# A change to a kernel

A Trainium2 kernel in raw Bass. Each change is traced through the code before it is run; then its result is given, and at the end why.

## The inputs

From the reference program:

~~~python
kernel_name = 'mk_pixart_resid_d1_seqx_r4_2f8f26'
~~~

The reference program's inputs, by name, type and shape:

~~~text
x: float32 [2, 1024, 256]
ctx_1024: float32 [2, 154, 256]
condB_tau: float32 [2]
fside_BxS2_0: float32 [2, 154]
L0_xcond_Wq: float32 [256, 256]
L0_xcond_bq: float32 [256]
L0_xcond_Wk: float32 [256, 256]
L0_xcond_bk: float32 [256]
L0_xcond_Wv: float32 [256, 256]
L0_xcond_bv: float32 [256]
L0_xcond_Wo: float32 [256, 256]
L0_xcond_bo: float32 [256]
L0_ffn_router_w: float32 [256, 8]
L0_ffn_router_b: float32 [8]
L0_ffn_w1: float32 [8, 256, 2048]
L0_ffn_b1: float32 [8, 2048]
L0_ffn_w2: float32 [8, 1024, 256]
L0_ffn_b2: float32 [8, 256]
~~~

## The kernel

This version passes the check below. Parts that the changes do not touch are left out, as marked.

~~~python
from contextlib import ExitStack
import numpy as np
import concourse.bass as bass
from concourse import mybir
ALU = mybir.AluOpType
ACT = mybir.ActivationFunctionType
AX_X = mybir.AxisListType.X
F32 = mybir.dt.float32
BF16 = mybir.dt.bfloat16
I32 = mybir.dt.int32
U32 = mybir.dt.uint32
P = 128
BATCH, SEQ, DIM = 2, 1024, 256
HEADS, HDIM = 16, 16
CTX = 154
CTX_PAD = 160
HEAD_ROWS = 128
REST = CTX - HEAD_ROWS
EXPERTS, HIDDEN = 8, 1024
EPS = 1e-5
SCALE = HDIM ** -0.5
TOKENS = BATCH * SEQ
TILES = TOKENS // P
CHUNK = 512
CHUNKS = TOKENS // CHUNK
TPC = CHUNK // P
KD = DIM // P
GROUPS = HEADS // 4
SLOT_TILES = TOKENS // P + EXPERTS - 1
QUARTERS = 4
HQ = HIDDEN // QUARTERS
KH = HQ // P
HIDDEN_BLOCKS = 2 * KH
BANK = 512
Q_PARTS = (0, 0, 1, 1, 0, 2)
K_PARTS = (0, 1, 0, 1, 2, 0)
SPLIT = len(Q_PARTS) * HDIM
STACK = SPLIT + 3
STACK_T = STACK + 3
HEADS_PER_BANK = BANK // CTX
SCORE_BANKS = -(-HEADS // HEADS_PER_BANK)
UNITS_PER_GROUP = 5
UNITS = GROUPS * UNITS_PER_GROUP
EXPERT_W = KD * 2 * HQ + KH * DIM
EARLY_EXPERTS = 2
MAX_AT = 0
UNIT_AT = 5
OUT_PERIOD = 4
TURN_O, NORMALISE, TURN_ON, COPY_ON, PROJECT, RESIDUAL, NORM2, TURN_X2, COPY_X2, ROUTE, LOGITS = 2, 3, 4, 5, 5, 6, 8, 10, 11, 11, 12
Q_AT = {2: (0, 3), 3: (0, 14)}
PROBS = 6
WARM_UPS = 24
GATHERS = 4
RING = 3
def constants():
    p = np.arange(P)
    parts = {
        "ident": np.eye(P),
        "upper": (p[:, None] < p[None, :]) * 1.0,
        "slot_in_tile": np.tile(p, (P, 1)),
        "first_expert": np.tile(EXPERTS - np.arange(EXPERTS), (P, 1)),
        "tile_starts": np.tile(np.arange(TILES) * P, (P, 1)),
        "slot_tile": np.tile(np.arange(SLOT_TILES), (P, 1)),
        "tile_of_token": np.tile(np.arange(TILES), (P, 1)),
        "row": p[:, None],
        "one8": np.ones((P, EXPERTS)),
        "spare_row": TOKENS + np.stack([np.tile(p[:, None], (1, SLOT_TILES)),
                                        P * np.arange(SLOT_TILES)[None, :] + p[:, None]], axis=1).reshape(P, -1),
        "carry": np.tile((np.arange(EXPERTS * TILES) % TILES > 0) * 1.0, (P, 1)),
        "rest_rows": ((p[:, None] // 32 == np.arange(4)[None, :]) & (p[:, None] % 32 < REST)) * 1.0,
    }
    at, spans = 0, {}
# ... lines 73 to 76 left out
CONSTANTS, SPANS = constants()
def build(nc, x, ctx_t, tau, delta, wq, bq, wk, bk, wv, bv, wo, bo, rw, rb, weights, b1, b2, const, ones, minus_ones, out,
          q_parts, k_parts, d_parts, rows):
    ctx = ExitStack()
    early = ExitStack()
    with ctx:
        def sb(name, shape, dt=F32, stack=ctx):
            return stack.enter_context(nc.sbuf_tensor(name, shape, dt))
        def bank(name):
            return ctx.enter_context(nc.psum_tensor(name, [P, BANK], F32))
        def sem(name):
            return ctx.enter_context(nc.semaphore(name))
        consts = sb("consts", [P, CONSTANTS.shape[1]])
        slot_row = sb("slot_row", [P, 2, SLOT_TILES], U32)
        tile_expert = sb("tile_expert", [1, SLOT_TILES], I32)
        def const_of(name):
            return consts[:, SPANS[name][0]:SPANS[name][1]]
        ident = const_of("ident")
# ... lines 95 to 119 left out
        x2n_t = sb("x2n_t", [P, TPC, KD, P], stack=early)
        bo_sb = sb("bo_sb", [P, DIM], stack=early)
        wo_sb = sb("wo_sb", [P, KD, DIM], stack=early)
        rw_sb = sb("rw_sb", [P, KD, EXPERTS], stack=early)
        rb_sb = sb("rb_sb", [P, EXPERTS], stack=early)
# ... lines 125 to 131 left out
        rstd1 = sb("rstd1", [P, TILES], stack=early)
        stats2 = sb("stats2", [P, TILES, 6], stack=early)
        mv2 = sb("mv2", [P, TILES, 2], stack=early)
        var2 = sb("var2", [P, TILES], stack=early)
        rstd2 = sb("rstd2", [P, TILES], stack=early)
        warm = sb("warm", [P, CHUNK], BF16, early)
        minus_half = sb("minus_half", [P, TPC], stack=early)
        logits = sb("logits", [P, TILES, EXPERTS], stack=early)
        upper_b = sb("upper_b", [P, P], BF16, early)
        ones_b = sb("ones_b", [P, P], BF16, early)
        setup = early.enter_context(ExitStack())
        v_tmp = sb("v_tmp", [P, BATCH, 2, DIM], stack=setup)
        ctx_sb = sb("ctx_sb", [P, KD, BATCH, CTX_PAD], stack=setup)
        k_full = sb("k_full", [P, BATCH, KD, CTX_PAD], stack=setup)
        k_rest = sb("k_rest", [P, BATCH, KD, CTX_PAD], stack=setup)
        k_split = sb("k_split", [P, BATCH, KD, 3, CTX_PAD], BF16, setup)
        delta_sb = sb("delta_sb", [BATCH, CTX], stack=setup)
        delta_rest = sb("delta_rest", [BATCH, CTX], stack=setup)
        delta_split = sb("delta_split", [BATCH, 3, CTX], BF16, setup)
# ... lines 151 to 163 left out
        slot_tile_of = sb("slot_tile_of", [P, TILES], stack=early)
        slot_lane = sb("slot_lane", [P, TILES], stack=early)
        passed = sb("passed", [P, TILES, SLOT_TILES], stack=early)
        lane_hot = sb("lane_hot", [P, TILES, P], BF16, early)
        tile_hot = sb("tile_hot", [P, TILES, 3, SLOT_TILES], BF16, early)
# ... lines 169 to 228 left out
        on_ready = sem("on_ready")
# ... lines 230 to 245 left out
        x2_done = sem("x2_done")
# ... lines 247 to 249 left out
        x2t_copied = sem("x2t_copied")
        logits_ready = sem("logits_ready")
        logits_done = sem("logits_done")
        onehot_done = sem("onehot_done")
        count_ready = sem("count_ready")
        hots_done = sem("hots_done")
# ... lines 256 to 268 left out
        def stack_slot(c):
            return (c + 2) % 3
        def out_ps(t):
            n = t % TPC if t >= TILES - TPC else 0
            return (work_ps, score_ps, st_ps, o_ps)[n]
        def slot_used(sem_of, engine, n, j):
            if j < RING:
                back = j + SLOT_TILES - max(i for i in range(SLOT_TILES) if i % RING == j)
            else:
                back = RING
            if not isinstance(n, int) or n >= back:
                engine.wait_ge(sem_of, n - back + 1)
        STEPS = SCORE_BANKS * TPC
        SCHEDULE = [(c, i) for c in range(-1, CHUNKS) for i in range(STEPS)] + [(CHUNKS, 0), (CHUNKS, 1)]
        def due(c, i, step):
            chunk, n = divmod(STEPS * (c - 1) + i - step, STEPS)
            return [TPC * chunk + n // OUT_PERIOD] if 0 <= chunk < CHUNKS - 1 and n in range(0, TPC * OUT_PERIOD, OUT_PERIOD) else []
        def unit_due(c, i, lag):
            chunk, unit = divmod(STEPS * c + i - UNIT_AT - lag, STEPS)
            return [(chunk, unit)] if 0 <= chunk < CHUNKS and unit < UNITS else []
        def q_due(c, i, step):
            return [chunk for chunk, at in Q_AT.items() if (c, i) == (at[0], at[1] + step)]
        @block.sync
        def _(sp):
# ... lines 293 to 302 left out
            sp.dma_start(wv_sb[:, :, :], wv.rearrange("(k p) n -> p k n", p=P)).then_inc(s_v_inputs, 16)
            sp.dma_start(bv_sb[:, :], bv.rearrange("(o n) -> o n", o=1).to_broadcast([P, DIM])).then_inc(s_v_inputs, 16)
            for c in range(1, CHUNKS):
                sp.dma_start(x_sb[:, TPC * c:TPC * (c + 1), :],
                             x[CHUNK * c:CHUNK * (c + 1), :].rearrange("(t p) d -> p t d", p=P)).then_inc(s_x[c], 16)
            sp.dma_start(wo_sb[:, :, :], wo.rearrange("(k p) n -> p k n", p=P)).then_inc(s_out_weights, 16)
            sp.dma_start(bo_sb[:, :], bo.rearrange("(o n) -> o n", o=1).to_broadcast([P, DIM])).then_inc(s_out_weights, 16)
            sp.dma_start(rw_sb[:, :, :], rw.rearrange("(k p) n -> p k n", p=P)).then_inc(s_out_weights, 16)
            sp.dma_start(rb_sb[:, :], rb.rearrange("(o n) -> o n", o=1).to_broadcast([P, EXPERTS])).then_inc(s_out_weights, 16)
            sp.dma_start(b1_sb[:, :, :], b1.rearrange("p (e m) -> p e m", m=HIDDEN_BLOCKS)).then_inc(s_biases, 16)
            for n in range(3):
# ... lines 314 to 318 left out
            def store_q(c):
                sp.wait_ge(q_low, c + 1)
                sp.dma_start(q_parts[c].rearrange("(m p) w s -> p m (w s)", p=P),
                             q_split[:, :, :, :].rearrange("p m w s -> p m (w s)")).then_inc(q_stored, 16)
            def load_q(c):
                sp.wait_ge(q_stored, 16 * (c + 1))
                if c >= 3:
                    sp.wait_ge(st_ready, UNITS * (c - 2))
                for n, part in enumerate(Q_PARTS):
                    src = q_parts[c][:, part, :].rearrange("(h d) s -> d h s", d=HDIM)
                    sp.dma_start(q_stack[HDIM * n:HDIM * (n + 1), stack_slot(c), :, :], src).then_inc(q_loaded[c], 16)
            def store_k(b):
                sp.wait_ge(k_split_done, b + 1)
                sp.dma_start(k_parts[b].rearrange("(m p) w s -> p m (w s)", p=P),
                             k_split[:, b, :, :, :].rearrange("p m w s -> p m (w s)")).then_inc(k_stored[b], 16)
            def load_k(b):
                src = d_parts[b].rearrange("w (o s) -> w o s", o=1).to_broadcast([3, HEADS, CTX])
                sp.dma_start(k_stack[SPLIT:STACK, b, :, 0:CTX], src).then_inc(k_loaded[b], 16)
                sp.wait_ge(k_stored[b], 16)
                for n, part in enumerate(K_PARTS):
                    src = k_parts[b][:, part, 0:CTX].rearrange("(h d) s -> d h s", d=HDIM)
                    sp.dma_start(k_stack[HDIM * n:HDIM * (n + 1), b, :, 0:CTX], src).then_inc(k_loaded[b], 16)
            def store_rows(t):
                sp.wait_ge(ln2_done, t + 1)
                sp.dma_start(rows[P * t:P * (t + 1), :], row_buf[:, t % TPC, :]).then_inc(rows_stored[t % TPC], 16)
            def load_experts(q, first, last):
                for e in range(first, last):
                    sp.dma_start(w_sb[:, (q % 2) * EXPERTS + e, :], weights[q, :, e, :]).then_inc(s_quarter[q], 16)
# ... lines 347 to 359 left out
            for c in range(-1, CHUNKS):
# ... lines 361 to 366 left out
                if c == CHUNKS - 1:
                    sp.wait_ge(st_ready, UNITS * c)
                    sp.wait_ge(max_loaded, 3 * 16 * CHUNKS)
                    load_experts(0, EARLY_EXPERTS, EXPERTS - 1)
                if c >= 1:
                    for t in range(TPC):
                        store_rows(TPC * (c - 1) + t)
            sp.wait_ge(st_ready, UNITS * CHUNKS)
            load_experts(0, EXPERTS - 1, EXPERTS)
            for t in range(TILES - TPC, TILES):
                store_rows(t)
            sp.wait_ge(pv_done, UNITS * CHUNKS)
            sp.dma_start(b2_sb[:, :, :].rearrange("p e n -> p (e n)"),
                         b2.rearrange("(o n) -> o n", o=1).to_broadcast([P, EXPERTS * DIM])).then_inc(s_biases, 16)
            for q in range(QUARTERS):
                if q == 1:
# ... lines 383 to 392 left out
        def _(pool):
# ... lines 394 to 398 left out
            def power(var, rstd, mv, t0, n, signal):
                pool.tensor_scalar(var[:, t0:t0 + n], mv[:, t0:t0 + n, 1], EPS, None, ALU.add).then_inc(pool_step, 1)
                count[0] += 1
                pool.wait_ge(pool_step, count[0])
                pool.tensor_tensor(rstd[:, t0:t0 + n], var[:, t0:t0 + n], minus_half[:, 0:n],
                                   ALU.pow).then_inc(signal, 1)
            count = [0]
            def power1(c):
                pool.wait_ge(ln1_stats, c + 1)
                if c == 0:
                    pool.wait_ge(pool_ready, 2)
                power(var1, rstd1, mv1, TPC * c, TPC, rstd1_done)
            def add_bo(c):
                pool.wait_ge(ln1_done, c + 1)
                if c == 0:
                    pool.wait_ge(s_out_weights, 64)
                at = x_sb[:, TPC * c:TPC * (c + 1), :]
                pool.tensor_tensor(at, at, bo_sb[:, :].rearrange("p (o n) -> p o n", o=1).to_broadcast([P, TPC, DIM]),
                                   ALU.add).then_inc(x_biased, 1)
            def power2(t):
                pool.wait_ge(ln2_stats, t + 1)
                power(var2, rstd2, mv2, t, 1, rstd2_done)
# ... lines 421 to 427 left out
            for b in range(BATCH):
                pool.wait_ge(v_copied, 2 * b + 1)
                pool.tensor_tensor(v_main[:, b, :, 0:HDIM], v_tmp[:, b, 0, :].rearrange("p (h d) -> p h d", d=HDIM),
                                   bv_sb[:, :].rearrange("p (h d) -> p h d", d=HDIM), ALU.add).then_inc(v_done, 1)
                pool.wait_ge(v_copied, 2 * b + 2)
                pool.tensor_tensor(v_tmp[:, b, 1, :], v_tmp[:, b, 1, :], bv_sb[:, :], ALU.add).then_inc(v_biased, 1)
                pool.wait_ge(v_biased, b + 1)
                pool.tensor_tensor(v_rest[:, b, :, :, 0:HDIM],
                                   v_tmp[:, b, 1, :].rearrange("p (g j d) -> p g j d", g=GROUPS, j=4), wide,
                                   ALU.mult).then_inc(v_done, 1)
                pool.tensor_copy(v_rest[:, b, :, :, HDIM],
                                 mask.rearrange("p (o j) -> p o j", o=1).to_broadcast([P, GROUPS, 4])).then_inc(v_done, 1)
            pool.memset(v_main[:, :, :, HDIM:HDIM + 1], 1.0).then_inc(v_done, 1)
            for c, i in SCHEDULE:
# ... lines 442 to 455 left out
            for n in range(TPC):
                pool.wait_ge(rows_stored[n], 16 * CHUNKS)
            def gather(j):
                if j >= GATHERS:
                    pool.wait_ge(xin_ready, j - GATHERS + 1)
                    pool.wait_ge(y_started, j - GATHERS + 1)
                pool.indirect_dma_start(slot_in[:, j % GATHERS, :], None, rows,
                                        bass.IndirectOffsetOnAxis(slot_row[:, 0, j:j + 1], 0)).then_inc(gathered[j % GATHERS], 16)
# ... lines 464 to 466 left out
            for j in range(SLOT_TILES):
                expert = pool.value_load(tile_expert[0:1, j:j + 1], min_val=0, max_val=EXPERTS - 1)
                pool.wait_ge(gathered[j % GATHERS], 16 * (j // GATHERS + 1))
                pool.tensor_tensor(y_acc[:, j, :], slot_in[:, j % GATHERS, DIM:2 * DIM],
                                   b2_sb[:, bass.ds(expert, 1), :].rearrange("p o n -> p (o n)"),
                                   ALU.add).then_inc(y_started, 1)
                if j + GATHERS < SLOT_TILES:
                    gather(j + GATHERS)
            for j in range(SLOT_TILES):
                pool.wait_ge(y_added, SLOT_TILES * (QUARTERS - 1) + j + 1)
                pool.indirect_dma_start(out, bass.IndirectOffsetOnAxis(slot_row[:, 1, j:j + 1], 0), y_acc[:, j, :],
                                        None).then_inc(s_out, 16)
            pool.wait_ge(s_out, 16 * SLOT_TILES)
        @block.tensor
        def _(pe):
# ... lines 482 to 485 left out
            def turn_x(c):
                pe.wait_ge(ln1_done, c + 1)
                if c >= 1:
                    pe.wait_ge(q_rest_done, KD * c)
                if c >= 2:
                    pe.wait_ge(mt_copied, 1)
                for k in range(KD):
                    for t in range(TPC):
                        ins = pe.transpose(work_ps[k][:, P * t:P * (t + 1)], xn[:, c % 2, t, P * k:P * (k + 1)], ident)
                    ins.then_inc(xt_ready, 1)
            def project_q(c):
                pe.wait_ge(xt_copied, KD * (c + 1))
                if c == 0:
                    pe.wait_ge(s_q_weights, 32)
                for m in range(KD):
                    for k in range(KD):
                        ins = pe.matmul(work_ps[m][:, :], wq_sb[:, k, P * m:P * (m + 1)], xn_t[:, k, :],
                                        start=(k == 0), stop=(k == KD - 1))
                    ins.then_inc(q_ready, 1)
            def scores(c, i):
                n = STEPS * c + i
                if n == 0:
                    pe.wait_ge(pool_ready, 5)
                    pe.wait_ge(ones_loaded, 64)
                    pe.wait_ge(k_split_done, 1)
                if i == 0 and c in (0, 2):
                    pe.wait_ge(k_loaded[c // 2], 16 * (len(K_PARTS) + 1))
                if i == 0:
# ... lines 514 to 517 left out
                for h in range(first, min(first + HEADS_PER_BANK, HEADS)):
                    at = CTX * (h - first)
                    ins = pe.matmul(score_ps[n % 2][:, at:at + CTX], q_stack[0:STACK, stack_slot(c), h, P * t:P * (t + 1)],
                                    k_stack[0:STACK, c // 2, h, 0:CTX], start=True, stop=True)
                ins.then_inc(score_ready, 1)
            def turn_max(c):
                pe.wait_ge(max_parts, c + 1)
                pe.wait_ge(ident_ready, 1)
                if c >= 2:
                    pe.wait_ge(logits_done, TPC * (c - 1))
                pe.wait_ge(q_rest_done, KD * (CHUNKS if c >= 1 else 2))
                turned = work_ps[1][0:3 * HEADS, 0:CHUNK // 2].bitcast(BF16)
                for t in range(TPC):
                    ins = pe.transpose(turned[:, P * t:P * (t + 1)],
                                       max_split[:, t, :, :].rearrange("p w h -> p (w h)"), ident_b)
                ins.then_inc(mt_ready, 1)
            def scores_t(c, u):
                n = UNITS * c + u
                if n == 0:
# ... lines 537 to 551 left out
            def values_rest(c, g):
                group = GROUPS * c + g
                pe.wait_ge(probs_ready, UNITS_PER_GROUP * group + 1)
                if group >= 2:
                    pe.wait_ge(o_copied, group - 1)
                pe.matmul(o_ps[group % 2][:, :], v_rest[:, c // 2, g, :, :].rearrange("p j n -> p (j n)"),
                          probs[:, UNITS_PER_GROUP * group % PROBS, :], start=True, stop=False,
                          skip_group_check=True).then_inc(pv_done, 1)
            def values(c, g):
                group = GROUPS * c + g
                n = UNITS_PER_GROUP * group + 1
                pe.wait_ge(probs_ready, n + 4)
                for j in range(4):
                    pe.matmul(o_ps[group % 2][32 * j:32 * j + 32, :], v_main[:, c // 2, 4 * g + j, :],
                              probs[:, (n + j) % PROBS, :], start=False, stop=True,
                              skip_group_check=True).then_inc(pv_done, 1)
            def turn_o(t):
                c = t // TPC
                pe.wait_ge(o_copied, GROUPS * (c + 1))
                if 1 <= t <= TILES - TPC:
                    pe.wait_ge(x2_done, t)
                if c == CHUNKS - 1:
                    pe.wait_ge(max_done, STEPS * CHUNKS)
                    pe.wait_ge(probs_ready, UNITS * CHUNKS)
                pe.wait_ge(q_rest_done, KD * CHUNKS)
                for g in range(GROUPS):
                    ins = pe.transpose(out_ps(t)[0][:, P * g:P * (g + 1)],
                                       attn_t[:, c % 2, g, P * (t % TPC):P * (t % TPC + 1)], ident)
                ins.then_inc(o_turned, 1)
            def turn_on(t):
                pe.wait_ge(on_ready, t + 1)
                if t >= TPC and t % TPC == 0:
                    pe.wait_ge(logits_done, t)
                elif t % TPC >= 2 and t < TILES - TPC:
                    pe.wait_ge(logits_done, t - 1)
                pe.wait_ge(mt_copied, min(t // TPC + 2, CHUNKS))
                for k in range(KD):
                    ins = pe.transpose(out_ps(t)[1][:, P * k:P * (k + 1)], attn[:, t % TPC, P * k:P * (k + 1)], ident)
                ins.then_inc(on_turned, 1)
            def project_out(t):
                pe.wait_ge(on_copied, t + 1)
                if t == 0:
                    pe.wait_ge(s_out_weights, 64)
                for k in range(KD):
                    ins = pe.matmul(out_ps(t)[0][:, 0:DIM], attn_nt[:, t % TPC, k, :], wo_sb[:, k, :],
                                    start=(k == 0), stop=(k == KD - 1))
                ins.then_inc(proj_ready, 1)
            def turn_x2(t):
                pe.wait_ge(ln2_done, t + 1)
                if t % TPC < TPC - 1 and t < TILES - TPC:
                    pe.wait_ge(on_copied, t + 2)
                for k in range(KD):
                    ins = pe.transpose(out_ps(t)[1][:, P * k:P * (k + 1)], row_buf[:, t % TPC, P * k:P * (k + 1)], ident)
                ins.then_inc(x2t_ready, 1)
            def route(t):
                pe.wait_ge(x2t_copied, t + 1)
                for k in range(KD):
                    ins = pe.matmul(out_ps(t)[1][:, 0:EXPERTS], x2n_t[:, t % TPC, k, :], rw_sb[:, k, :],
                                    start=(k == 0), stop=(k == KD - 1))
                ins.then_inc(logits_ready, 1)
            turn_x(0)
            project_q(0)
            pe.wait_ge(s_k_inputs, 64)
            for b, ps in enumerate((score_ps, o_ps)):
                for m in range(KD):
                    for k in range(KD):
                        ins = pe.matmul(ps[m][:, 0:CTX_PAD], wk_sb[:, k, P * m:P * (m + 1)], ctx_sb[:, k, b, :],
# ... lines 619 to 634 left out
            for c, i in SCHEDULE:
                for chunk in q_due(c, i, 0):
                    turn_x(chunk)
                for chunk in q_due(c, i, 1):
                    project_q(chunk)
                if c + 1 < CHUNKS:
                    scores(c + 1, i)
                for chunk, unit in unit_due(c, i, 0):
                    scores_t(chunk, unit)
                for chunk, unit in unit_due(c, i, 1):
                    if unit % UNITS_PER_GROUP == 0:
                        values_rest(chunk, unit // UNITS_PER_GROUP)
                    if unit % UNITS_PER_GROUP == UNITS_PER_GROUP - 1:
                        values(chunk, unit // UNITS_PER_GROUP)
                if 0 <= c < CHUNKS and i == MAX_AT:
                    turn_max(c)
                for at, step in ((TURN_O, turn_o), (PROJECT, project_out), (TURN_X2, turn_x2), (ROUTE, route),
                                 (TURN_ON, turn_on)):
                    for t in due(c, i, at):
                        step(t)
            for step in (turn_o, turn_on, project_out, turn_x2, route):
                for t in range(TILES - TPC, TILES):
                    step(t)
            pe.wait_ge(onehot_done, 1)
            hot = onehot_b[:, :, :].rearrange("p t e -> p (t e)")
            pe.matmul(score_ps[0][:, 0:TILES * EXPERTS], upper_b[:, :], hot, start=True, stop=True).then_inc(count_ready, 1)
            pe.matmul(score_ps[1][:, 0:TILES * EXPERTS], ones_b[:, :], hot, start=True, stop=True).then_inc(count_ready, 1)
            pe.wait_ge(hots_done, 1)
            for t in range(TILES):
                ins = pe.matmul(st_ps[0][:, 0:3 * SLOT_TILES], lane_hot[:, t, :],
                                tile_hot[:, t, :, :].rearrange("p w j -> p (w j)"), start=(t == 0), stop=(t == TILES - 1))
            ins.then_inc(info_ready, 1)
            experts = [None] * SLOT_TILES
            def load_expert(j):
                experts[j] = pe.value_load(tile_expert[0:1, j:j + 1], min_val=0, max_val=EXPERTS - 1)
            def turn_in(j):
                pe.wait_ge(gathered[j % GATHERS], 16 * (j // GATHERS + 1))
                if j >= 2:
                    pe.wait_ge(xin_copied, j - 1)
                for k in range(KD):
                    ins = pe.transpose(xin_ps[j % 2][:, P * k:P * (k + 1)], slot_in[:, j % GATHERS, P * k:P * (k + 1)], ident)
                ins.then_inc(xin_ready, 1)
            def up(n, j):
                slot_used(biased, pe, n, j)
                pe.wait_ge(w1_moved, n + 1)
                for m in range(HIDDEN_BLOCKS):
                    for k in range(KD):
                        ins = pe.matmul(h_ps[j % RING][:, P * m:P * (m + 1)], w1_now[:, j % RING, k, P * m:P * (m + 1)],
                                        slot_xt[:, j, k, :], start=(k == 0), stop=(k == KD - 1))
                ins.then_inc(h_ready, 1)
            def down(n, j, buffer):
                slot_used(y_added, pe, n, j)
                pe.wait_ge(u_ready, n + 1)
                for k in range(KH):
                    at = KD * 2 * HQ + k * DIM
                    ins = pe.matmul(y_ps[j % RING][:, 0:DIM], act_ut[:, j % RING, k, :],
                                    w_sb[:, bass.ds(buffer + experts[j], 1), at:at + DIM].rearrange("p o n -> p (o n)"),
                                    start=(k == 0), stop=(k == KH - 1))
                ins.then_inc(y_ready, 1)
# ... lines 694 to 717 left out
        def _(act):
            def copy_xt(c):
                for k in range(KD):
                    act.wait_ge(xt_ready, KD * c + k + 1)
                    if c >= 1 and k == 0:
                        act.wait_ge(q_ready, KD * c)
                    act.activation(xn_t[:, k, :], work_ps[k][:, :], ACT.Copy).then_inc(xt_copied, 1)
            def q_highs(c):
                if c == 0:
                    act.wait_ge(s_q_weights, 32)
                for m in range(KD):
                    act.wait_ge(q_ready, KD * c + m + 1)
                    if c >= 1 and m == 0:
                        act.wait_ge(q_stored, 16 * c)
                    act.activation(q_split[:, m, 0, :], work_ps[m][:, :], ACT.Identity,
                                   bias=bq_sb[:, m:m + 1]).then_inc(q_high, 1)
            def copy_max(c):
                act.wait_ge(mt_ready, c + 1)
                if c >= 2:
                    act.wait_ge(max_loaded, 3 * 16 * (c - 1))
                act.activation(max_t[0:3 * HEADS, c % 2, :], work_ps[1][0:3 * HEADS, 0:CHUNK // 2].bitcast(BF16),
                               ACT.Copy).then_inc(mt_copied, 1)
            def load_max(c):
                act.wait_ge(mt_copied, c + 1)
                for part in range(3):
                    act.dma_start(q_stack[STACK + part:STACK + part + 1, stack_slot(c), :, :],
                                  max_t[HEADS * part:HEADS * (part + 1), c % 2, :]).then_inc(max_loaded, 16)
            def exps(c, u):
                n = UNITS * c + u
                act.wait_ge(st_ready, n + 1)
                if n >= PROBS:
                    act.wait_ge(pv_done, n - PROBS + 1)
                act.activation(probs[:, n % PROBS, :], st_ps[n % 2][:, :], ACT.Exp, scale=SCALE).then_inc(probs_ready, 1)
            def copy_o(c, g):
                group = GROUPS * c + g
                act.wait_ge(pv_done, UNITS_PER_GROUP * (group + 1))
                if c >= 2:
                    act.wait_ge(o_turned, TPC * (c - 1))
                act.activation(attn_t[:, c % 2, g, :], o_ps[group % 2][:, :], ACT.Copy).then_inc(o_copied, 1)
            def copy_on(t):
                act.wait_ge(on_turned, t + 1)
                if t >= TPC:
                    act.wait_ge(proj_ready, t - TPC + 1)
                act.activation(attn_nt[:, t % TPC, :, :].rearrange("p k n -> p (k n)"), out_ps(t)[1][:, 0:DIM],
                               ACT.Copy).then_inc(on_copied, 1)
            def copy_x2(t):
                act.wait_ge(x2t_ready, t + 1)
                if t >= TPC:
                    act.wait_ge(logits_ready, t - TPC + 1)
                act.activation(x2n_t[:, t % TPC, :, :].rearrange("p k n -> p (k n)"), out_ps(t)[1][:, 0:DIM],
                               ACT.Copy).then_inc(x2t_copied, 1)
            copy_xt(0)
            q_highs(0)
            copy_xt(1)
            q_highs(1)
            for b in range(BATCH):
                for ps, dst in ((st_ps, v_tmp[:, b, 0, :]), (o_ps, v_tmp[:, b, 1, :])):
                    act.wait_ge(v_ready, 2 * b + (1 if ps is st_ps else 2))
                    act.activation(dst, ps[b][:, 0:DIM], ACT.Copy).then_inc(v_copied, 1)
            for c, i in SCHEDULE:
# ... lines 778 to 796 left out
            def copy_in(j):
                act.wait_ge(xin_ready, j + 1)
                act.activation(slot_xt[:, j, :, :].rearrange("p k n -> p (k n)"), xin_ps[j % 2][:, 0:DIM],
                               ACT.Copy).then_inc(xin_copied, 1)
            def move_w1(n, j, buffer):
                slot_used(h_ready, act, n, j)
                act.activation(w1_now[:, j % RING, :, :].rearrange("p k n -> p (k n)"),
                               w_sb[:, bass.ds(buffer + experts[j], 1), 0:KD * 2 * HQ].rearrange("p o n -> p (o n)"),
                               ACT.Copy).then_inc(w1_moved, 1)
            def gates(n, j):
                slot_used(u_ready, act, n, j)
                act.wait_ge(biased, n + 1)
                act.activation(gate[:, j % RING, :, :], hidden[:, j % RING, KH:2 * KH, :], ACT.Sigmoid).then_inc(gate_ready, 1)
            def load_expert(j):
                experts[j] = act.value_load(tile_expert[0:1, j:j + 1], min_val=0, max_val=EXPERTS - 1)
# ... lines 812 to 840 left out
        def _(dve):
            count = [0]
            def step(ins):
                ins.then_inc(dve_step, 1)
                count[0] += 1
            def settle():
                dve.wait_ge(dve_step, count[0])
            def split3(full, rest, high, mid, low, signal):
                settle()
                step(dve.tensor_copy(high, full))
                settle()
                step(dve.tensor_tensor(rest, full, high, ALU.subtract))
                settle()
                step(dve.tensor_copy(mid, rest))
                settle()
                dve.tensor_tensor(low, rest, mid, ALU.subtract).then_inc(signal, 1)
            def stats1_of(c):
                dve.wait_ge(s_x[c], 16)
                for t in range(TPC * c, TPC * (c + 1)):
                    step(dve.bn_stats(stats1[:, t, :], x_sb[:, t, :]))
                settle()
                for t in range(TPC * c, TPC * (c + 1)):
                    ins = dve.bn_aggr(mv1[:, t, :], stats1[:, t, :])
                ins.then_inc(ln1_stats, 1)
            def norm1(c):
                dve.wait_ge(rstd1_done, c + 1)
                if c >= 2:
                    dve.wait_ge(xt_ready, KD * (c - 1))
                for t in range(TPC):
                    n = TPC * c + t
                    ins = dve.tensor_scalar(xn[:, c % 2, t, :], x_sb[:, n, :], mv1[:, n, 0:1], rstd1[:, n:n + 1],
                                            ALU.subtract, ALU.mult)
                ins.then_inc(ln1_done, 1)
            def rest_of_q(c):
                for m in range(KD):
                    dve.wait_ge(q_high, KD * c + m + 1)
                    dve.scalar_tensor_tensor(q_rest[:, m, :], work_ps[m][:, :], bq_sb[:, m:m + 1], q_split[:, m, 0, :],
                                             ALU.add, ALU.subtract).then_inc(q_rest_done, 1)
                dve.wait_ge(q_rest_done, KD * (c + 1))
                step(dve.tensor_copy(q_split[:, :, 1, :], q_rest[:, :, :]))
                settle()
                dve.tensor_tensor(q_split[:, :, 2, :], q_rest[:, :, :], q_split[:, :, 1, :],
                                  ALU.subtract).then_inc(q_low, 1)
            def split_k(b, ps):
                for m in range(KD):
                    dve.wait_ge(k_ready, KD * b + m + 1)
                    step(dve.tensor_scalar(k_full[:, b, m, :], ps[m][:, 0:CTX_PAD], bk_sb[:, m:m + 1], tau_sb[:, b:b + 1],
                                           ALU.add, ALU.mult))
                split3(k_full[:, b, :, :], k_rest[:, b, :, :], k_split[:, b, :, 0, :], k_split[:, b, :, 1, :],
                       k_split[:, b, :, 2, :], k_split_done)
# ... lines 891 to 898 left out
            rest_of_q(0)
            dve.wait_ge(s_k_inputs, 64)
            split_k(0, score_ps)
            split_k(1, o_ps)
            rest_of_q(1)
            dve.wait_ge(s_consts, 16)
            dve.tensor_copy(ident_b, ident).then_inc(ident_ready, 1)
            step(dve.tensor_copy(upper_b[:, :], const_of("upper")))
            step(dve.memset(ones_b[:, :], 1.0))
            def maxes(c, i):
                n = STEPS * c + i
                t, first = i // SCORE_BANKS, HEADS_PER_BANK * (i % SCORE_BANKS)
                k = min(HEADS_PER_BANK, HEADS - first)
                dve.wait_ge(score_ready, n + 1)
                dve.tensor_reduce(row_max[:, c % 2, t, first:first + k],
                                  score_ps[n % 2][:, 0:k * CTX].rearrange("p (h s) -> p h s", s=CTX), AX_X,
                                  ALU.max).then_inc(max_done, 1)
            def split_max(c):
                dve.wait_ge(max_done, STEPS * (c + 1))
                if c >= 1:
                    dve.wait_ge(mt_ready, c)
                split3(row_max[:, c % 2, :, :], max_rest[:, :, :], max_split[:, :, 0, :], max_split[:, :, 1, :],
                       max_split[:, :, 2, :], max_parts)
            def normalise(t):
                dve.wait_ge(o_turned, t + 1)
                o = out_ps(t)[0][:, :].rearrange("p (h n) -> p h n", n=32)
                step(dve.reciprocal(inverse[:, t % TPC, :], o[:, :, HDIM]))
                settle()
                if t >= TPC:
                    dve.wait_ge(on_turned, t - TPC + 1)
                dve.tensor_tensor(attn[:, t % TPC, :].rearrange("p (h d) -> p h d", d=HDIM), o[:, :, 0:HDIM],
                                  inverse[:, t % TPC, :].rearrange("p (h o) -> p h o", o=1).to_broadcast([P, HEADS, HDIM]),
                                  ALU.mult).then_inc(on_ready, 1)
            def residual(t):
                dve.wait_ge(proj_ready, t + 1)
                if t == 0:
                    dve.wait_ge(zeros_stored, 16)
                dve.wait_ge(x_biased, t // TPC + 1)
                if t >= TPC:
                    dve.wait_ge(rows_stored[t % TPC], 16 * (t // TPC))
                    dve.wait_ge(x2t_ready, t - TPC + 1)
                dve.tensor_tensor(row_buf[:, t % TPC, DIM:2 * DIM], out_ps(t)[0][:, 0:DIM], x_sb[:, t, :],
                                  ALU.add).then_inc(x2_done, 1)
            def stats2_of(t):
                dve.wait_ge(x2_done, t + 1)
                step(dve.bn_stats(stats2[:, t, :], row_buf[:, t % TPC, DIM:2 * DIM]))
                settle()
                dve.bn_aggr(mv2[:, t, :], stats2[:, t, :]).then_inc(ln2_stats, 1)
            def norm2(t):
                dve.wait_ge(rstd2_done, t + 1)
                dve.tensor_scalar(row_buf[:, t % TPC, 0:DIM], row_buf[:, t % TPC, DIM:2 * DIM], mv2[:, t, 0:1],
                                  rstd2[:, t:t + 1], ALU.subtract, ALU.mult).then_inc(ln2_done, 1)
            def logits_of(t):
                dve.wait_ge(logits_ready, t + 1)
                if t == 0:
                    dve.wait_ge(s_out_weights, 64)
                dve.tensor_tensor(logits[:, t, :], out_ps(t)[1][:, 0:EXPERTS], rb_sb[:, :], ALU.add).then_inc(logits_done, 1)
            for c, i in SCHEDULE:
                for chunk in q_due(c, i, 2):
                    rest_of_q(chunk)
                for at, do in ((LOGITS, logits_of), (NORMALISE, normalise), (RESIDUAL, residual), (NORM2, norm2)):
                    for t in due(c, i, at):
                        do(t)
                if c + 1 < CHUNKS:
                    maxes(c + 1, i)
                    if i == STEPS - 1:
                        split_max(c + 1)
                for t in due(c, i, RESIDUAL):
                    stats2_of(t)
                if i == 8 and c + 3 < CHUNKS:
                    stats1_of(c + 3)
                if i == 10 and c + 3 < CHUNKS:
                    norm1(c + 3)
            for do in (normalise, residual, stats2_of, norm2, logits_of):
                for t in range(TILES - TPC, TILES):
                    do(t)
            def wide_e(ap):
                return ap.rearrange("p (t o) -> p t o", o=1).to_broadcast([P, TILES, EXPERTS])
            def row_e(ap):
                return ap.rearrange("p (o e) -> p o e", o=1).to_broadcast([P, TILES, EXPERTS])
            dve.wait_ge(logits_done, TILES)
            step(dve.tensor_reduce(best[:, :], logits[:, :, :], AX_X, ALU.max))
            settle()
# ... lines 982 to 1014 left out
            settle()
            step(dve.tensor_reduce(slot[:, :], place[:, :, :], AX_X, ALU.add))
            settle()
            def wide_j(ap):
                return ap.rearrange("p (t o) -> p t o", o=1).to_broadcast([P, TILES, SLOT_TILES])
            def row_j(ap):
                return ap.rearrange("p (o j) -> p o j", o=1).to_broadcast([P, TILES, SLOT_TILES])
            step(dve.tensor_scalar(slot_lane[:, :], slot[:, :], 1.0 / P, None, ALU.mult))
            step(dve.tensor_scalar(row_f[:, 0, :], const_of("slot_tile"), 1.0, None, ALU.add))
            settle()
            step(dve.tensor_tensor(passed[:, :, :], wide_j(slot_lane[:, :]), row_j(row_f[:, 0, :]), ALU.is_ge))
            settle()
            step(dve.tensor_reduce(slot_tile_of[:, :], passed[:, :, :], AX_X, ALU.add))
            settle()
            step(dve.scalar_tensor_tensor(slot_lane[:, :], slot_tile_of[:, :], -float(P), slot[:, :], ALU.mult, ALU.add))
            step(dve.tensor_tensor(passed[:, :, :], wide_j(slot_tile_of[:, :]), row_j(const_of("slot_tile")), ALU.is_equal))
            settle()
            step(dve.tensor_tensor(lane_hot[:, :, :],
                                   slot_lane[:, :].rearrange("p (t o) -> p t o", o=1).to_broadcast([P, TILES, P]),
                                   const_of("slot_in_tile").rearrange("p (o n) -> p o n", o=1).to_broadcast([P, TILES, P]),
                                   ALU.is_equal))
            step(dve.tensor_tensor(tile_hot[:, :, 0, :], passed[:, :, :], wide_j(const_of("tile_of_token")), ALU.mult))
            step(dve.tensor_scalar(tile_hot[:, :, 1, :], passed[:, :, :], const_of("row"), None, ALU.mult))
            step(dve.tensor_copy(tile_hot[:, :, 2, :], passed[:, :, :]))
            settle()
            dve.sem_inc(hots_done, 1)
            step(dve.tensor_tensor(ended[:, :, :],
                                   const_of("slot_tile").rearrange("p (j o) -> p j o", o=1).to_broadcast([P, SLOT_TILES, EXPERTS]),
                                   last_tile[:, :].rearrange("p (o e) -> p o e", o=1).to_broadcast([P, SLOT_TILES, EXPERTS]),
                                   ALU.is_ge))
            settle()
            step(dve.tensor_reduce(expert_f[:, :], ended[:, :, :], AX_X, ALU.add))
            settle()
            dve.tensor_scalar(tile_expert[:, :], expert_f[0:1, :], float(EXPERTS - 1), None, ALU.min).then_inc(routed, 1)
            dve.wait_ge(info_ready, 1)
            step(dve.tensor_copy(flat(slot_info[:, :, :]), st_ps[0][:, 0:3 * SLOT_TILES]))
            settle()
            step(dve.scalar_tensor_tensor(row_f[:, 0, :], slot_info[:, 0, :], float(P), slot_info[:, 1, :], ALU.mult, ALU.add))
            step(dve.tensor_scalar(unused[:, :], slot_info[:, 2, :], -1.0, 1.0, ALU.mult, ALU.add))
            settle()
            def both(ap):
                return ap.rearrange("p (o j) -> p o j", o=1).to_broadcast([P, 2, SLOT_TILES])
            step(dve.tensor_tensor(spare[:, :, :], both(unused[:, :]),
                                   const_of("spare_row").rearrange("p (w j) -> p w j", w=2), ALU.mult))
            settle()
            dve.tensor_tensor(slot_row[:, :, :], spare[:, :, :], both(row_f[:, 0, :]), ALU.add).then_inc(routed, 1)
            experts = [None] * SLOT_TILES
            def bias(n, j, first):
                slot_used(u_ready, dve, n, j)
                dve.wait_ge(h_ready, n + 1)
                b1_now = b1_sb[:, bass.ds(first + experts[j], 1), :].rearrange("p o (m n) -> p (o m) n", n=1)
                dve.tensor_tensor(hidden[:, j % RING, :, :], h_ps[j % RING][:, :].rearrange("p (m n) -> p m n", n=P),
                                  b1_now.to_broadcast([P, HIDDEN_BLOCKS, P]), ALU.add).then_inc(biased, 1)
            def gated(n, j):
                slot_used(y_ready, dve, n, j)
                dve.wait_ge(gate_ready, n + 1)
                dve.tensor_tensor(act_ut[:, j % RING, :, :], hidden[:, j % RING, 0:KH, :], gate[:, j % RING, :, :],
                                  ALU.mult).then_inc(u_ready, 1)
            def add_y(n, j, known=None):
                dve.wait_ge(y_ready, n + 1)
                if known is not None and known < SLOT_TILES:
                    dve.wait_ge(y_started, j + 1)
                dve.tensor_tensor(y_acc[:, j, :], y_ps[j % RING][:, 0:DIM], y_acc[:, j, :], ALU.add).then_inc(y_added, 1)
            dve.wait_ge(s_biases, 32)
            dve.wait_ge(routed, 2)
# ... lines 1080 to 1101 left out
def kernel(**inputs):
# ... lines 1103 to 1109 left out
    arrays = {
# ... lines 1111 to 1124 left out
        "minus_ones": np.tile(np.where(np.arange(CTX_PAD) < CTX, -1.0, 0.0).astype(mybir.dt.np(BF16)),
# ... lines 1126 to 1129 left out
    for name, value in arrays.items():
        value = np.ascontiguousarray(value)
        feeds[f"in_{name}_dram"] = value
        args.append(nc.dram_tensor(f"in_{name}_dram", value.shape, mybir.dt.from_np(value.dtype), kind="ExternalInput").ap())
    args.append(nc.dram_tensor("out_dram", (TOKENS + P * SLOT_TILES, DIM), F32, kind="ExternalOutput").ap())
    args.append(nc.dram_tensor("q_parts", (CHUNKS, DIM, 3, CHUNK), BF16).ap())
    args.append(nc.dram_tensor("k_parts", (BATCH, DIM, 3, CTX_PAD), BF16).ap())
    args.append(nc.dram_tensor("d_parts", (BATCH, 3, CTX), BF16).ap())
    args.append(nc.dram_tensor("rows", (TOKENS + P, 2 * DIM), F32).ap())
# ... lines 1139 to 1142 left out
~~~

## The check

Each version is built for the chip and then run in the instruction-level simulator with its race detector on. The run must end, and the outputs must be finite and agree with the reference within bounds. A version can fail by a data race, a semaphore race, a deadlock, NaN or inf, wrong values, a read of memory that it has not written, or a refusal by the build. The simulator fills memory that was never written with NaN and refuses most reads of bytes that still belong to an earlier tile.

## Change 1, to the kernel above

~~~diff
--- before.py
+++ after.py
@@ -46,7 +46,7 @@
 MAX_AT = 0
 UNIT_AT = 5
 OUT_PERIOD = 4
-TURN_O, NORMALISE, TURN_ON, COPY_ON, PROJECT, RESIDUAL, NORM2, TURN_X2, COPY_X2, ROUTE, LOGITS = 2, 3, 4, 5, 5, 6, 8, 10, 11, 11, 12
+TURN_O, NORMALISE, TURN_ON, COPY_ON, PROJECT, RESIDUAL, NORM2, TURN_X2, COPY_X2, ROUTE, LOGITS = 2, 3, 4, 5, 5, 6, 8, 10, 11, 12, 13
 Q_AT = {2: (0, 3), 3: (0, 14)}
 PROBS = 6
 WARM_UPS = 24
@@ -138,6 +138,7 @@
         minus_half = sb("minus_half", [P, TPC], stack=early)
         logits = sb("logits", [P, TILES, EXPERTS], stack=early)
         upper_b = sb("upper_b", [P, P], BF16, early)
+        lanes_b = sb("lanes_b", [P, P], BF16, early)
         ones_b = sb("ones_b", [P, P], BF16, early)
         setup = early.enter_context(ExitStack())
         v_tmp = sb("v_tmp", [P, BATCH, 2, DIM], stack=setup)
@@ -524,7 +525,7 @@
                 pe.wait_ge(max_parts, c + 1)
                 pe.wait_ge(ident_ready, 1)
                 if c >= 2:
-                    pe.wait_ge(logits_done, TPC * (c - 1))
+                    pe.wait_ge(x2t_copied, TPC * (c - 1))
                 pe.wait_ge(q_rest_done, KD * (CHUNKS if c >= 1 else 2))
                 turned = work_ps[1][0:3 * HEADS, 0:CHUNK // 2].bitcast(BF16)
                 for t in range(TPC):
@@ -568,7 +569,9 @@
             def turn_o(t):
                 c = t // TPC
                 pe.wait_ge(o_copied, GROUPS * (c + 1))
-                if 1 <= t <= TILES - TPC:
+                if t > 0 and t % TPC == 0:
+                    pe.wait_ge(logits_done, t)
+                elif t > 0 and c < CHUNKS - 1:
                     pe.wait_ge(x2_done, t)
                 if c == CHUNKS - 1:
                     pe.wait_ge(max_done, STEPS * CHUNKS)
@@ -580,16 +583,18 @@
                 ins.then_inc(o_turned, 1)
             def turn_on(t):
                 pe.wait_ge(on_ready, t + 1)
-                if t >= TPC and t % TPC == 0:
-                    pe.wait_ge(logits_done, t)
+                if t > 0 and t % TPC == 0:
+                    pe.wait_ge(x2t_copied, t)
                 elif t % TPC >= 2 and t < TILES - TPC:
-                    pe.wait_ge(logits_done, t - 1)
+                    pe.wait_ge(x2t_copied, t - 1)
                 pe.wait_ge(mt_copied, min(t // TPC + 2, CHUNKS))
                 for k in range(KD):
                     ins = pe.transpose(out_ps(t)[1][:, P * k:P * (k + 1)], attn[:, t % TPC, P * k:P * (k + 1)], ident)
                 ins.then_inc(on_turned, 1)
             def project_out(t):
                 pe.wait_ge(on_copied, t + 1)
+                if t % TPC >= 2 and t < TILES - TPC:
+                    pe.wait_ge(logits_done, t - 1)
                 if t == 0:
                     pe.wait_ge(s_out_weights, 64)
                 for k in range(KD):
@@ -605,8 +610,14 @@
                 ins.then_inc(x2t_ready, 1)
             def route(t):
                 pe.wait_ge(x2t_copied, t + 1)
+                if t % TPC < TPC - 2 and t < TILES - TPC:
+                    pe.wait_ge(on_ready, t + 3)
+                elif t < TILES - TPC:
+                    pe.wait_ge(x2_done, TPC * (t // TPC + 1))
+                else:
+                    pe.wait_ge(x2_done, t + 1)
                 for k in range(KD):
-                    ins = pe.matmul(out_ps(t)[1][:, 0:EXPERTS], x2n_t[:, t % TPC, k, :], rw_sb[:, k, :],
+                    ins = pe.matmul(out_ps(t)[0][:, 0:EXPERTS], x2n_t[:, t % TPC, k, :], rw_sb[:, k, :],
                                     start=(k == 0), stop=(k == KD - 1))
                 ins.then_inc(logits_ready, 1)
             turn_x(0)
@@ -648,7 +659,7 @@
                         values(chunk, unit // UNITS_PER_GROUP)
                 if 0 <= c < CHUNKS and i == MAX_AT:
                     turn_max(c)
-                for at, step in ((TURN_O, turn_o), (PROJECT, project_out), (TURN_X2, turn_x2), (ROUTE, route),
+                for at, step in ((ROUTE, route), (TURN_O, turn_o), (PROJECT, project_out), (TURN_X2, turn_x2),
                                  (TURN_ON, turn_on)):
                     for t in due(c, i, at):
                         step(t)
@@ -659,8 +670,8 @@
             hot = onehot_b[:, :, :].rearrange("p t e -> p (t e)")
             pe.matmul(score_ps[0][:, 0:TILES * EXPERTS], upper_b[:, :], hot, start=True, stop=True).then_inc(count_ready, 1)
             pe.matmul(score_ps[1][:, 0:TILES * EXPERTS], ones_b[:, :], hot, start=True, stop=True).then_inc(count_ready, 1)
-            pe.wait_ge(hots_done, 1)
             for t in range(TILES):
+                pe.wait_ge(hots_done, 2 + t + 1)
                 ins = pe.matmul(st_ps[0][:, 0:3 * SLOT_TILES], lane_hot[:, t, :],
                                 tile_hot[:, t, :, :].rearrange("p w j -> p (w j)"), start=(t == 0), stop=(t == TILES - 1))
             ins.then_inc(info_ready, 1)
@@ -905,6 +916,7 @@
             dve.tensor_copy(ident_b, ident).then_inc(ident_ready, 1)
             step(dve.tensor_copy(upper_b[:, :], const_of("upper")))
             step(dve.memset(ones_b[:, :], 1.0))
+            step(dve.tensor_copy(lanes_b[:, :], const_of("slot_in_tile")))
             def maxes(c, i):
                 n = STEPS * c + i
                 t, first = i // SCORE_BANKS, HEADS_PER_BANK * (i % SCORE_BANKS)
@@ -952,7 +964,7 @@
                 dve.wait_ge(logits_ready, t + 1)
                 if t == 0:
                     dve.wait_ge(s_out_weights, 64)
-                dve.tensor_tensor(logits[:, t, :], out_ps(t)[1][:, 0:EXPERTS], rb_sb[:, :], ALU.add).then_inc(logits_done, 1)
+                dve.tensor_tensor(logits[:, t, :], out_ps(t)[0][:, 0:EXPERTS], rb_sb[:, :], ALU.add).then_inc(logits_done, 1)
             for c, i in SCHEDULE:
                 for chunk in q_due(c, i, 2):
                     rest_of_q(chunk)
@@ -1027,17 +1039,14 @@
             step(dve.tensor_reduce(slot_tile_of[:, :], passed[:, :, :], AX_X, ALU.add))
             settle()
             step(dve.scalar_tensor_tensor(slot_lane[:, :], slot_tile_of[:, :], -float(P), slot[:, :], ALU.mult, ALU.add))
-            step(dve.tensor_tensor(passed[:, :, :], wide_j(slot_tile_of[:, :]), row_j(const_of("slot_tile")), ALU.is_equal))
-            settle()
-            step(dve.tensor_tensor(lane_hot[:, :, :],
-                                   slot_lane[:, :].rearrange("p (t o) -> p t o", o=1).to_broadcast([P, TILES, P]),
-                                   const_of("slot_in_tile").rearrange("p (o n) -> p o n", o=1).to_broadcast([P, TILES, P]),
-                                   ALU.is_equal))
-            step(dve.tensor_tensor(tile_hot[:, :, 0, :], passed[:, :, :], wide_j(const_of("tile_of_token")), ALU.mult))
-            step(dve.tensor_scalar(tile_hot[:, :, 1, :], passed[:, :, :], const_of("row"), None, ALU.mult))
-            step(dve.tensor_copy(tile_hot[:, :, 2, :], passed[:, :, :]))
-            settle()
-            dve.sem_inc(hots_done, 1)
+            step(dve.tensor_tensor(tile_hot[:, :, 2, :], wide_j(slot_tile_of[:, :]), row_j(const_of("slot_tile")), ALU.is_equal))
+            settle()
+            dve.tensor_tensor(tile_hot[:, :, 0, :], tile_hot[:, :, 2, :], wide_j(const_of("tile_of_token")),
+                              ALU.mult).then_inc(hots_done, 1)
+            dve.tensor_scalar(tile_hot[:, :, 1, :], tile_hot[:, :, 2, :], const_of("row"), None, ALU.mult).then_inc(hots_done, 1)
+            for t in range(TILES):
+                dve.tensor_scalar(lane_hot[:, t, :], lanes_b[:, :], slot_lane[:, t:t + 1], None,
+                                  ALU.is_equal).then_inc(hots_done, 1)
             step(dve.tensor_tensor(ended[:, :, :],
                                    const_of("slot_tile").rearrange("p (j o) -> p j o", o=1).to_broadcast([P, SLOT_TILES, EXPERTS]),
                                    last_tile[:, :].rearrange("p (o e) -> p o e", o=1).to_broadcast([P, SLOT_TILES, EXPERTS]),
~~~

### Trace

1. The hunks, in order.
- Constants: ROUTE 11→12, LOGITS 12→13.
- New `lanes_b` [P, P] BF16 on `early`, 256 bytes per partition.
- `turn_max`: the wait on `logits_done` becomes one on `x2t_copied`.
- `turn_o`: `logits_done >= t` at chunk starts, otherwise `x2_done >= t` before the last chunk.
- `turn_on`: its `logits_done` waits become `x2t_copied`.
- `project_out`: a new wait, `logits_done >= t - 1`, for the third and fourth tile of a chunk.
- `route`: three new wait branches; output moves from `out_ps(t)[1]` to `out_ps(t)[0]`.
- PE step order: `route` comes first.
- Slot-info matmul: per-tile waits on `hots_done`.
- DVE: writes `lanes_b`; `logits_of` reads bank [0].
- DVE one-hots: `tile_hot[:, :, 2, :]` is built directly, `lane_hot` is built in 16 instructions, and `hots_done` rises 18 times.

2. Schedule numbers. HEADS_PER_BANK = 512 // 154 = 3, SCORE_BANKS = 6, STEPS = 24. `due` covers chunks 0 to 2, and tile n of a chunk runs step s at i = 4n + s in the following c. On PE, tile 0 has o2, on4, p5, x11, r12. Tile 1 has o6, on8, p9, x15, r16; tile 2 has o10, on12, p13, x19, r20; tile 3 has o14, on16, p17, x23, r24, which is i = 0 of the next c. Bank `work_ps[0]` therefore sees o0 p0 o1 p1 o2 r0 p2 o3 r1 p3 r2 r3 o4.

3. First trips in bank 0. o1 and o2 wait `x2_done` 1 and 2, so the residual reads are over. r0 waits `on_ready` 3, after both reads of `normalise(2)`. p2 waits `logits_done` 1, so r0's result has been read. o3 waits `x2_done` 3; r1 waits `on_ready` 4; p3 waits `logits_done` 2; r2 waits `x2_done` 4. Up to r2 each write is ordered after its predecessor's reader.

4. Deadlock question: can the new waits close a cycle? r0 at PE 12 needs `normalise(2)` at DVE 11, which needs o2 at PE 10. p2 at PE 13 needs `logits_of(0)`, first on DVE at 13, which needs r0. p3 at 17 needs `logits_of(1)` at 17, after r1 at 16. r2 at 20 needs `residual(3)` at 18. `turn_o(4)` at 26 needs `logits_of(3)` at 25. For tile 11, `logits_of` falls at (4, 1), which SCHEDULE includes, before tail `turn_o(12)` waits `logits_done` 12. No cycle appears.

5. Bank 1 now holds on, x2t and the max transposes only. `turn_on(2)` waits `x2t_copied` 1 and `turn_on(3)` waits 2. `turn_x2(0..2)` wait `on_copied` 2, 3 and 4. `turn_x2(3)` at 23 follows r2, which waited `x2t_copied` 3. `turn_on(4)` waits `x2t_copied` 4 and also `mt_copied`. `turn_max(2)` waits `x2t_copied` 4. These close.

6. The pair left over is r2 then r3. Both write `out_ps(t)[0][:, 0:EXPERTS]`, the same eight columns of `work_ps[0]`, and `logits_of` of the third tile reads them between. What makes `route` of the fourth tile wait for that read? Its own lines are `pe.wait_ge(x2t_copied, t + 1)` and `pe.wait_ge(x2_done, TPC * (t // TPC + 1))`. Neither is `logits_done`; `project_out` of the fourth tile waited only for the second tile's logits.

7. Indirect order through DVE: `turn_x2` of the fourth tile waits `ln2_done`, signalled by `norm2` at DVE 4·3 + 8 = 20. `logits_of` of the third tile is now at 4·2 + 13 = 21, after it. With LOGITS = 12 it stood at 20, listed ahead of NORM2, so that `ln2_done` covered it. The change removes this cover. `residual` of the fourth tile is at 18, also earlier.

8. For chunks 0 and 1, PE still issues `scores(c + 1, i)`, and DVE runs `maxes` at 21 and 22 after that `logits_of`. If the scores wait for reuse of `score_ps` sits in the omitted part of `scores`, it could supply an order there; those lines are not decided here.

9. For chunk 2 the step runs at c = 3, where `if c + 1 < CHUNKS` is false on both engines: no scores, no maxes. Tiles are 10 and 11: `route(10)` at (3, 20), `logits_of(10)` at DVE (3, 21), `turn_x2(11)` at (3, 23), `route(11)` at (4, 0).
- `route(11)` waits `x2t_copied` 12 and `x2_done` 12.
- `x2t_copied` comes from `copy_x2(11)`, whose waits are `x2t_ready` 12 and `logits_ready` 8.
- `x2t_ready` comes from `turn_x2(11)`, which waits `ln2_done` 12, signalled at DVE 20.
- `values` and `values_rest` wait on ACT signals (`probs_ready`, `o_copied`). Part of `scores_t` is left out; the printed `exps` and `copy_o` carry no logits signal.
- `turn_max` is not issued at c = 4, and `turn_o(12)`, with `logits_done` 12, follows `route(11)`.
No printed path leads from `logits_of(10)` completing to `route(11)` starting.

10. The consequence: TensorE writes columns 0:8 of a PSUM bank while VectorE may still read them. The Trainium skill's PSUM page says such an access by two engines in one bank and quadrant is neither arbitrated nor stalled, and must be guarded with semaphores. `logits_ready` orders only `route(10)` before the read, so write-after-read is open.

11. One-hots. `settle()` before the two products covers `tile_hot[:, :, 2, :]` and `slot_lane`. The products raise `hots_done` to 2, and each `lane_hot` tile adds one. PE at t = 0 waits 3 and at t = 15 waits 18, the final count. VectorE is FIFO, so the counts name the right instructions. `lanes_b` holds 0 to 127, exact in BF16, and is written at setup before the later `settle()` calls. The per-partition scalar `slot_lane` is F32 in SBUF, and 256 bytes is small growth.

12. Tail tiles 12 to 15 use separate bank pairs; `route` waits `x2_done` t + 1 there, after `residual(t)` has read. The count matmuls follow `onehot_done`, which comes after `logits_done` 16. These close.

13. Weighing: waits, counts and operands elsewhere hold. The one fault is `route(11)` against `logits_of(10)` in `work_ps[0]`, on printed lines with nothing to order it. The forecast is a data race on PSUM, met before any value is compared.

Verdict before the run: it fails with a data race (chance of passing: 10 in 100).

### Result

The version failed with a data race.

~~~text
PsumBankConflict: PSUM bank conflict (core 0): PE WRITE(bank6) and the earlier DVE READ(bank6) both use PSUM bank 6, partitions 0-31, and nothing orders them: the earlier instruction is DVE instruction #280 and engine PE is only synchronized with DVE instructions through #279.
Prior Instruction I-5803 : DVE TensorTensor wait:S[logits_ready]>=11 out=[dt.float32@logits_set+80:[[128, 128], [1, 8]]] in=[dt.float32@bank6_set:[[512, 128], [1, 8]], dt.float32@rb_sb_set:[[8, 128], [1, 8]]] op=AluOpType.add  update:S[logits_done]++1
Current Instruction I-2054 :  PE Matmult wait:S[x2_done]>=12 out=[dt.float32@bank6_set:[[512, 128], [1, 8]]] in=[dt.float32@rw_sb_set:[[16, 128], [1, 8]], dt.float32@x2n_t_set+768:[[1024, 128], [1, 128]]] start_tensor_calc=True stop_tensor_calc=False tile_size=(128, 128) tile_position=(0, 0) 
~~~

## Trying a fix

Steps 6 and 9 found this fault. The DVE read waiting `logits_ready` 11 is `logits_of(10)`; the PE write waiting `x2_done` 12, on buffer 3 of `x2n_t`, is `route(11)`. The latter needs `logits_done` 11, its own `t`, before writing bank6.

~~~diff
--- before.py
+++ after.py
@@ -615,4 +615,5 @@
                 elif t < TILES - TPC:
                     pe.wait_ge(x2_done, TPC * (t // TPC + 1))
+                    pe.wait_ge(logits_done, t)
                 else:
                     pe.wait_ge(x2_done, t + 1)
~~~

The wait orders the third tile's logits read before the fourth tile's `route` in chunks 0 to 2. The read stands on DVE at step 21 and `route` at 24, so no cycle closes. For the third tile the count repeats what `project_out` already waited for. Later faults may have been hidden: the per-tile `hots_done` counts, or the space that `lanes_b` shifts. The printed lines support both, so a pass is likely. Chance of passing: 86 in 100.

The patched version passed the check.

The run confirms that `pe.wait_ge(logits_done, t)` closes the reported pair; the patched version was not run on a chip. It cures the fault, and the pass also shows that neither the `hots_done` counts nor the space of `lanes_b` hid a second one. It gives up only the unsafe overlap. In the same branch the third tile's wait adds nothing after `project_out`. The same wait in `turn_x2` of the fourth tile would also serve.

## Why change 1 failed

The deciding rule, that two engines on one bank and quadrant need an order, comes from the message and the Trainium skill's PSUM page. Before the change the logits read came ahead of the fourth tile's `norm2` on VectorE, and `turn_x2` waits for that signal. On a chip an overlap raises an error and can spoil the read, so harm is possible, depending on timing (not run).

The trace in hindsight. Steps 6, 7 and 9 decided it: the missing wait, the cover lost when LOGITS moved, and the tiles 10 and 11 where no printed path remains. Steps 2, 5 and 9 place `turn_x2` one step late: `TURN_X2` is 10, so the four tiles of a chunk run it at 10, 14, 18 and 22, and `turn_x2(11)` stands at (3, 22). The finding does not change, since 22 is still after the third tile's route at 20 and `norm2` of the fourth tile at 20. Step 5 is also wrong in its word "only": `turn_x` and `project_q` of chunks 2 and 3 write `work_ps[1]` too, at c = 0, and the unchanged `q_rest_done` wait in `turn_max` stands before the later writes. Step 8 left chunks 0 and 1 open because part of `scores` is not printed. The report at tile 11 fits an order there through `score_ps`, likely, but does not prove it. Step 9 also met left-out lines of `scores_t`; the message confirms that nothing else orders this pair. The patched version supports steps 4, 11 and 12, since it keeps those lines and runs to the end.

To carry over. When a change moves a PSUM result to another bank or delays its reader, list every write to that bank in issue order and find what orders each write after the read before it, a wait of its own or an indirect order, especially in the last chunk where other work on the queues falls away.
